# A change to a kernel

A Trainium2 kernel in Tile. Each change is traced through the code before it is run; then its result is given, and at the end why.

## The inputs

From the reference program:

~~~python
kernel_name = 'mk_prb_d2_jaxref_r8_9703f1'
~~~

The reference program's inputs, by name, type and shape:

~~~text
L0_attn_x: float32 [4, 256, 512]
L0_attn_Wq_d: float32 [512, 12]
L0_attn_bq_d: float32 [12]
L0_attn_W_qk: float32 [12, 128]
L0_attn_b_qk: float32 [128]
L0_attn_Wkv_d: float32 [512, 4]
L0_attn_bkv_d: float32 [4]
L0_attn_Wv_u: float32 [4, 512]
L0_attn_bv_u: float32 [512]
L0_attn_Wo: float32 [512, 512]
L0_attn_bo: float32 [512]
L0_ffn_W_gate: float16 [1792, 512]
L0_ffn_W_up: float16 [1792, 512]
L0_ffn_W_down: float16 [512, 1792]
L1_attn_in_proj_w: float32 [512, 2048]
L1_attn_conv_w: float32 [1024, 4]
L1_attn_conv_b: float32 [1024]
L1_attn_x_proj_w: float32 [64, 1024]
L1_attn_dt_proj_w: float32 [1024, 32]
L1_attn_dt_bias: float32 [1024]
L1_attn_A_log: float32 [1024, 16]
L1_attn_D_param: float32 [1024]
L1_attn_out_proj_w: float32 [512, 1024]
L1_attn_dt_ln_w: float32 [32]
L1_attn_B_ln_w: float32 [16]
L1_attn_C_ln_w: float32 [16]
L1_ffn_base_W: float32 [512, 512]
L1_ffn_router_W: float32 [8, 512]
L1_ffn_lora_A: float32 [8, 512, 16]
L1_ffn_lora_B: float32 [8, 16, 512]
~~~

## The kernel

This version passes the check below. Parts that the changes do not touch are left out, as marked.

~~~python
from contextlib import ExitStack
import concourse.bass as bass
import concourse.tile as tile
from concourse import mybir
from concourse._compat import with_exitstack
F16 = mybir.dt.float16
F32 = mybir.dt.float32
F32R = mybir.dt.float32r
AF = mybir.ActivationFunctionType
ALU = mybir.AluOpType
AX = mybir.AxisListType
PSUM = bass.MemoryType.PSUM
DRAM = bass.MemoryType.DRAM
P = 128
B, S, D = 4, 256, 512
T = B * S
NTB = T // P
HC = D // P
NH, KVL, QL = 32, 4, 12
M = 1792
MC = M // P
DIN, NST, KC, RK = 1024, 16, 4, 32
DC = DIN // P
NE, LR = 8, 16
NG = 4
NB = P // NG
LN_EPS = 1e-5
RMS_EPS = 1e-6
C_ID, C_REP, C_MK, C_MQ, C_REV, C_BLK, C_END = 0, 128, 256, 260, 264, 280, 344
V_CW, V_CB, V_DB, V_AL, V_D, V_END = 0, 4, 5, 6, 22, 23
# ... lines 31 to 55 left out
):
    nc = tc.nc
    mm = nc.tensor.matmul
    ctx.enter_context(tc.manual_schedule())
    keep = ctx.enter_context(tc.tile_pool(name="keep", bufs=1))
    x = keep.tile([P, NTB, D], F32, name="x")
    cst = keep.tile([P, C_END], F32, name="cst")
    def load_block(tb, eng):
        eng.dma_start(x[:, tb, :], x_d[tb * P : (tb + 1) * P, :])
    load_block(0, nc.scalar)
    nc.sync.dma_start(cst, cst_d)
    load_block(1, nc.scalar)
    load_block(2, nc.sync)
    load_block(3, nc.sync)
    ident = cst[:, C_ID : C_ID + P]
    rep = cst[:, C_REP : C_REP + P]
    eps = keep.tile([P, 3], F32, name="eps")
    nc.vector.memset(eps[:, 0:1], LN_EPS)
    nc.vector.memset(eps[:, 1:2], RMS_EPS)
    nc.vector.memset(eps[:, 2:3], -1.0)
    l0 = ctx.enter_context(ExitStack())
    psmm = ctx.enter_context(tc.tile_pool(name="psmm", bufs=3, space=PSUM))
    ps0 = ExitStack()
    pssc = ps0.enter_context(tc.tile_pool(name="pssc", bufs=2, space=PSUM))
    psav = ps0.enter_context(tc.tile_pool(name="psav", bufs=1, space=PSUM))
    att = ExitStack()
    ap1 = att.enter_context(tc.tile_pool(name="att", bufs=1, side="right"))
    wlat = ap1.tile([P, HC, 40], F32, name="wlat")
    nc.sync.dma_start(wlat[:, :, 0:32], wlat_d[:, :, 0:32])
    nc.sync.dma_start(wlat[:, :, 32:40], wlat_d[:, :, QL : QL + 8])
    wqk = ap1.tile([QL, 1 + 2 * P], F32, name="wqk")
    nc.sync.dma_start(wqk, wqk_d)
    blat = ap1.tile([P, 3], F32, name="blat")
    nc.sync.dma_start(blat, blat_d)
    mat = l0.enter_context(tc.tile_pool(name="mat", bufs=1))
    m_att = mat.tile([P, 2, D], F32, name="m_att")
    live = {}
    fold = ExitStack()
    make = fold.enter_context(tc.tile_pool(name="fold", bufs=1))
    bo = mat.tile([1, D + P], F32, name="bo")
    idh = ident.rearrange("p (g h r) -> p g h r", g=4, h=4)
    zq = make.tile([P, 4, 4 + P], F32, name="zq")
    nc.gpsimd.memset(zq, 0.0)
    zs = make.tile([40, 4, P], F32, name="zs")
    nc.gpsimd.memset(zs, 0.0)
    zz = make.tile([40, S], F32, name="zz")
    nc.gpsimd.memset(zz, 0.0)
    selq = ap1.tile([P, 4, 4 + P], F32R, name="selq")
    selk = ap1.tile([40, 4, P], F32R, name="selk")
    ks = ap1.tile([40, S], F32R, name="ks")
    mask = ap1.tile([P, 8], F32, name="mask")
    zk = ap1.tile([P, NTB, 56], F32, name="zk")
    nc.gpsimd.memset(zk, 0.0)
    mpl2 = []
    for i in range(2):
        t = ap1.tile([P, 2, 4, 32], F32, name=f"mpl{i}")
        nc.gpsimd.memset(t, 0.0)
        mpl2.append(t)
    def selections():
        zh = zq[:, :, 4:].rearrange("p g (h r) -> p g h r", h=4)
        for r in (0, 8):
            nc.gpsimd.tensor_copy(zh[:, :, :, r : r + 4], idh[:, :, :, 0:4])
        nc.gpsimd.tensor_copy(selq, zq)
        for h4 in range(4):
            for k in range(2):
                nc.gpsimd.tensor_copy(
                    zs[32 * k : 32 * k + 8, h4, 32 * h4 + 8 * k : 32 * h4 + 8 * k + 8].rearrange(
                        "p (a r) -> p a r", a=2
                    ),
                    ident[32 * k : 32 * k + 8, 32 * k : 32 * k + 4].unsqueeze(1)
                    .to_broadcast([8, 2, 4]),
                )
            nc.gpsimd.tensor_copy(
                zs[0:8, h4, 32 * h4 + 16 : 32 * h4 + 24], ident[0:8, 4:5].to_broadcast([8, 8])
            )
        nc.gpsimd.tensor_copy(selk, zs)
        nc.gpsimd.tensor_copy(ks, zz)
    def masks():
        nc.vector.tensor_reduce(
            mask, ident.rearrange("p (h r) -> p r h", h=4)[:, 16:24, :], AX.X, ALU.add
        )
        nc.vector.tensor_scalar_mul(mask, mask, -1.0)
    def fold_load():
        live["wvt"] = ffn.tile([P, 4, P], F32, tag="g", name="wvt", bufs=2)
        nc.sync.dma_start(live["wvt"], wvt_d)
        live["wo"] = ap1.tile([P, 4, D], F32, tag="pe", name="wo", bufs=2)
        nc.sync.dma_start(live["wo"], wo_d)
        nc.sync.dma_start(bo, bo_d)
    def fold_att(hf):
        wvt, wo = live["wvt"], live["wo"]
        pm = psmm.tile([P, D], F32, tag="mm", name="pm")
        for c in range(2):
            mm(pm, lhsT=wvt[:, 2 * hf + c, :], rhs=wo[:, 2 * hf + c, :],
               start=(c == 0), stop=(c == 1 and hf == 1))
        if hf == 0:
            mm(pm, lhsT=bo[:, D : D + P], rhs=bo[:, 0:D], start=False, stop=True)
        nc.scalar.copy(m_att[:, hf, :], pm)
    tok = {}
    def ln_begin(th):
        tok[th] = (
            ap1.tile([P, HC, 512], F32, tag="pe", name="xnT", bufs=2),
            tuple(ffn.tile([P, HC, 512], F32R, tag=f"x{n}", name=f"x{n}") for n in ("hi", "lo")),
            ap1.tile([P, 4, 2], F32, tag="ln_mv", name="mv"),
            ap1.tile([P, 4], F32, tag="ln_rs", name="rs"),
        )
    def ln_stats(th, i):
        mv = tok[th][2]
        st = ap1.tile([P, 6], F32, tag="ln_st", name="st", bufs=2)
        nc.vector.bn_stats(st, x[:, 4 * th + i, :])
        nc.vector.bn_aggr(mv[:, i, :], st)
    def ln_root(th, i, n):
        mv, rs = tok[th][2:]
        nc.scalar.activation(rs[:, i : i + n], mv[:, i : i + n, 1], AF.Sqrt, bias=eps[:, 0:1])
    def ln_scale(th, i, n):
        mv, rs = tok[th][2:]
        nc.vector.reciprocal(rs[:, i : i + n], rs[:, i : i + n])
        for k in range(i, i + n):
            xn = ap1.tile([P, D], F32, tag="ln_xn", name="xn", bufs=2)
            nc.vector.tensor_scalar(
                xn, x[:, 4 * th + k, :], mv[:, k, 0:1], rs[:, k : k + 1], ALU.subtract, ALU.mult
            )
            tok[th, k] = xn
    def ln_turn(th, i):
        xnT, (hi, lo) = tok[th][:2]
        pt = psmm.tile([P, HC, P], F32, tag="mm", name="pt")
        for hc in range(HC):
            nc.tensor.transpose(pt[:, hc, :], tok[th, i][:, hc * P : (hc + 1) * P], ident)
        w = slice(i * P, (i + 1) * P)
        nc.scalar.copy(hi[:, :, w], pt)
        nc.scalar.copy(xnT[:, :, w], pt)
        tok[th, i] = pt
    def ln_rest(th, i):
        hi, lo = tok[th][1]
        w = slice(i * P, (i + 1) * P)
        nc.vector.tensor_tensor(lo[:, :, w], tok[th, i], hi[:, :, w].bitcast(F32), ALU.subtract)
    qs, kms = {}, {}
    def latents(b):
        xnT = tok[b // 2][0][:, :, b % 2 * S : (b % 2 + 1) * S]
        pl = psmm.tile([P, 2, S], F32, tag="mm", name="pl")
        for hc in range(HC):
            mm(pl[:40, 0, :], lhsT=wlat[:, hc, :], rhs=xnT[:, hc, :],
               start=(hc == 0), stop=(hc == HC - 1))
        kT = ap1.tile([8, S], F32, tag="kT", name="kT")
        nc.scalar.activation(kT, pl[32:40, 0, :], AF.Identity, bias=blat[32:40, 2:3])
        nc.scalar.copy(ks[0:8, :], kT)
        nc.vector.tensor_tensor(ks[32:40, :], kT, ks[0:8, :].bitcast(F32), ALU.subtract)
        cq = ap1.tile([P, 512], F32, tag="rd", name="cq")[:QL, 0:S]
# ... lines 203 to 205 left out
        km = ap1.tile([P, 4, S], F32R, tag="km", name="km", bufs=2)
        for h in range(2):
            p = psmm.tile([P, 2, S], F32, tag="mm", name="pkm")
            for i in range(2):
                mm(p[:, i, :], lhsT=selk[:, 2 * h + i, :], rhs=ks, start=True, stop=True)
            (nc.scalar.copy if h else nc.vector.tensor_copy)(km[:, 2 * h : 2 * h + 2, :], p)
        kms[b] = km
        yield
        pq = psmm.tile([P, 2, S], F32, tag="mm", name="pq")
        q8 = ap1.tile([P, 2, S], F32, tag="q8", name="q8")
        for hf in range(2):
            mm(pq[:, hf, :], lhsT=wqk[:, 1 + hf * P : 1 + (hf + 1) * P], rhs=cq,
               start=True, stop=True)
        for hf in range(2):
            nc.vector.tensor_scalar(
                q8[:, hf, :], pq[:, hf, :], blat[:, hf : hf + 1], 1.0 / KVL**0.5,
                ALU.add, ALU.mult,
            )
        part = [ap1.tile([P, 2, S], F32R, tag=f"q{n}", name=f"q{n}") for n in ("hi", "lo")]
        nc.scalar.copy(part[0], q8)
        nc.vector.tensor_tensor(part[1], q8, part[0].bitcast(F32), ALU.subtract)
        yield
        pz = psmm.tile([P, 2, 8], F32, tag="mm", name="pz")
# ... lines 229 to 232 left out
        qg = ap1.tile([P, 4, 2, S], F32R, tag="qg", name="qg", bufs=2)
        qs[b] = qg
        for gq in range(4):
            p = psmm.tile([P, 2, S], F32, tag="mm", name="pqg")
            for hf in range(2):
                for k in range(2):
                    mm(p[:, hf, :], lhsT=selq[:, gq, 4 - 4 * k : 4 - 4 * k + P],
                       rhs=part[k][:, hf, :], start=(k == 0), stop=(k == 1))
            (nc.scalar.copy if gq % 2 else nc.vector.tensor_copy)(qg[:, gq], p)
            yield
    def scores_max(b, j):
        gq, hf, qb = j // 4, j // 2 % 2, j % 2
        sc = pssc.tile([P, 2, 512], F32, tag="sc", name="sc")
        for hp in range(2):
            mm(sc[:, hp, :], lhsT=qs[b][:, gq, hf, qb * P : (qb + 1) * P],
               rhs=kms[b][:, 2 * hp : 2 * hp + 2, :], start=True, stop=True)
        nc.vector.tensor_reduce(
            mpl2[b % 2][:, qb, :, 16 + 2 * gq + hf].rearrange("p (a i) -> p a i", a=2),
            sc.rearrange("p a (i k) -> p a i k", i=2), AX.X, ALU.max,
        )
    def put_max(b):
        pm = psmm.tile([P, S], F32, tag="mm", name="pmT")
# ... lines 255 to 267 left out
    def attend(b, k, t):
        c, h4 = k // 4, k % 4
        if t == 0:
            pes[b, k] = ap1.tile([P, 4, 512], F32, tag="pe", name="pe", bufs=2)
        sc = pssc.tile([P, 2, 512], F32, tag="sc", name="scT")
        for j in range(2):
            mm(sc[:, j, :], lhsT=kms[b][:, h4, c * P : (c + 1) * P], rhs=qs[b][:, 2 * t + j],
               start=True, stop=True)
        nc.scalar.activation(pes[b, k][:, 2 * t : 2 * t + 2, :], sc, AF.Exp)
    def weigh(b, k):
        c, h4 = k // 4, k % 4
        if k == 0:
            avs[b] = psav.tile([P, 2, S], F32, tag="av", name="av")
        for gq in range(4):
            mm(avs[b][32 * gq : 32 * gq + 32].rearrange("p a b -> p (a b)"),
               lhsT=zk[:, 2 * b + c, 24 - 8 * h4 : 56 - 8 * h4], rhs=pes[b, k][:, gq, :],
               start=(c == 0 and h4 == 0), stop=(c == 1 and h4 == 3))
    def normalize(b, ff):
        o8 = ap1.tile([P, 2, S], F32, tag="q8", name="o8")
        nc.scalar.copy(o8, avs[b])
        go(ff, 3)
        pd = psmm.tile([P, 2, S], F32, tag="mm", name="pden")
        mm(pd.rearrange("p a b -> p (a b)"), lhsT=rep, rhs=o8.rearrange("p a b -> p (a b)"),
           start=True, stop=True)
        rd = ap1.tile([P, 2, S], F32, tag="rd", name="rd")
# ... lines 293 to 302 left out
    NW = 2 * MC
    def load_w(i):
        if i < 2 * NW:
            t = ffn.tile([P, HC, P], F32R, tag="wgu", name="wgu", bufs=5)
            nc.gpsimd.dma_start(t, wgu_d[i % NW // 2, :, i % 2])
            wgus[i] = t
    def gate_up(th):
        hi, lo = hids[th]
        xs = tok[th][1]
        for m in range(MC):
            for k in range(2):
# ... lines 314 to 317 left out
                ps = psmm.tile([P, 512], F32, tag="mm", name="pg" if k == 0 else "pu")
# ... lines 319 to 324 left out
                if k == 0:
                    g = ffn.tile([P, 512], F32, tag="g", name="g", bufs=2)
# ... lines 327 to 333 left out
    def down(th, i):
        tb = 4 * th + i
        po = psmm.tile([P, D], F32, tag="mm", name="po")
# ... lines 337 to 340 left out
        for m in range(MC):
            for j in range(2):
                mm(po, lhsT=hids[th][j][:, m, i * P : (i + 1) * P], rhs=wd[:, m, :],
                   start=False, stop=(m == MC - 1 and j == 1))
            if m < MC - 1 or th:
                yield
        nc.vector.tensor_tensor(x[:, tb, :], x[:, tb, :], po, ALU.add)
        yield
    def go(gen, n=1000):
        for _ in range(n):
            if next(gen, 1) == 1:
                break
    def hidden(th):
        o8ns[th] = hid.tile([P, 2, 512], F32, tag="o8n", name="o8n")
        hids[th] = tuple(
            hid.tile([P, MC, 512], F32R, tag=f"h{n}", name=f"h{n}") for n in ("hi", "lo")
        )
    def attention(b, ff, after, first, step, side=()):
# ... lines 359 to 380 left out
    ffn = att.enter_context(tc.tile_pool(name="ffn", bufs=1, side="right"))
# ... lines 382 to 403 left out
    hid = l0.enter_context(tc.tile_pool(name="hid", bufs=1))
    wd = hid.tile([P, MC, D], F32R, name="wd")
# ... lines 406 to 412 left out
    for j in range(16):
        scores_max(0, j)
        if j in (4, 8):
            fold_att(j // 8)
            go(ff, 1)
        else:
            go(ff, 2 if j % 3 else 1)
        if j % 2 == 1:
            go(second, 1)
    go(second)
    attention(0, ff, True, 8, 4)
    attention(1, ff, False, 8, 2, [(ln_begin, 1)] + [(ln_stats, 1, i) for i in range(4)]
              + [(ln_root, 1, 0, 4), (ln_scale, 1, 0, 2)])
# ... lines 426 to 447 left out
    ff = gate_up(1)
    attention(2, ff, True, 10, 4)
    attention(3, ff, False, 10, 4)
    go(ff)
    att.close()
    ps0.close()
    w1 = ctx.enter_context(tc.tile_pool(name="w1", bufs=1, side="right"))
    psx = ctx.enter_context(tc.tile_pool(name="psx", bufs=1, space=PSUM))
    psy = ctx.enter_context(tc.tile_pool(name="psy", bufs=1, space=PSUM))
    psb = ctx.enter_context(tc.tile_pool(name="psb", bufs=1, space=PSUM))
    scr = ctx.enter_context(tc.tile_pool(name="scr", bufs=4, space=DRAM))
    HALF = DC // 2
    NP = DC // 2
    NU = NST // NG
    PER = DC * NU
    xns, xcs, nrms, dts, szs, crows = {}, {}, {}, {}, {}, {}
    def weights(d, c0):
        t = w1.tile([P, 2, HC, P], F32, tag="w_in", name="w_in", bufs=3)
        nc.sync.dma_start(t, d[:, c0 : c0 + 2])
        return t
    w_of = {}
    w_of["x", 0, 0] = weights(inx_d, 0)
    vec = w1.tile([P, DC, V_END], F32, name="vec")
    nc.sync.dma_start(vec, vec_d)
    w_of["x", 0, 1] = weights(inx_d, 2)
    xpw = w1.tile([P, DC, 64], F32, name="xpw")
    nc.sync.dma_start(xpw, xp_d)
    lnw = w1.tile([64, 1], F32, name="lnw")
    nc.sync.dma_start(lnw, lnw_d)
    dtw = w1.tile([RK, DIN], F32, name="dtw")
    nc.sync.dma_start(dtw, dtw_d)
    w_of["x", 0, 2] = weights(inx_d, 4)
    al = w1.tile([P, DC, NG, NST], F32, tag="u", name="al")
    for n in range(NG):
        for k in range(NG):
            nc.sync.dma_start(
                al[n * NB : (n + 1) * NB, :, k, :],
                vec_d[k * NB : (k + 1) * NB, :, V_AL : V_AL + NST],
            )
    aneg = w1.tile([P, DC, NG, NU], F32, name="aneg")
    stack = w1.tile([P, NB], F32, name="stack")
    bcsel = w1.tile([64, 2, NU, P], F32, name="bcsel")
    nc.vector.tensor_copy(
        bcsel.rearrange("p k g (n j) -> p (k g n) j", n=NG),
        ident[0:64, RK : RK + 2 * NST].unsqueeze(2).to_broadcast([64, 2 * NST, NB]),
    )
    nc.vector.tensor_reduce(stack, ident.rearrange("p (n j) -> p j n", n=NG), AX.X, ALU.add)
    dgs = w1.tile([P, DC, P], F32, name="dgs")
    pads = []
    for i in range(2):
        t = w1.tile([P, 2, KC - 1 + S], F32, name=f"pad{i}")
        nc.gpsimd.memset(t[:, :, 0 : KC - 1], 0.0)
        pads.append(t)
    decay = []
    def decay_tile(pool):
        t = pool.tile([P, NG, S], F32, name=f"decay{len(decay)}")
        nc.gpsimd.memset(t[:, :, 0:1], 0.0)
        decay.append(t)
    decay_tile(w1)
    ysum = psy.tile([P, S], F32, name="ysum")
    brow = [psb.tile([P, 2, S], F32, name=f"brow{i}") for i in range(2)]
    def odd(b):
        return act if b % 2 else w1
    def exp_set():
        nc.scalar.preload_act_table_set("natural_log_exp_and_others")
    def inv_root(out, v, e):
        nc.scalar.activation(out, v, AF.Ln, bias=e)
        nc.scalar.activation(out, out, AF.Exp, scale=-0.5)
    def norm_stats(b):
        mv = w1.tile([P, 2, 2], F32, tag="mv1", name="mv1", bufs=2)
        for i in range(2):
            st = w1.tile([P, 6], F32, tag="st1", name="st1", bufs=2)
            nc.vector.bn_stats(st, x[:, 2 * b + i, :])
            nc.vector.bn_aggr(mv[:, i, :], st)
        rs = w1.tile([P, 2], F32, tag="rsn", name="rsn", bufs=2)
        inv_root(rs, mv[:, :, 1], eps[:, 0:1])
        live["ln", b] = mv, rs
    def norm_scale(b):
        mv, rs = live["ln", b]
        sh = w1.tile([P, 2], F32, tag="sh1", name="sh1", bufs=2)
        nc.vector.scalar_tensor_tensor(sh, mv[:, :, 0], -1.0, rs, ALU.mult, ALU.mult)
        out = []
        for i in range(2):
            t = w1.tile([P, D], F32, tag="xnt", name="xnt", bufs=2)
            nc.scalar.activation(t, x[:, 2 * b + i, :], AF.Identity, bias=sh[:, i : i + 1],
                                 scale=rs[:, i : i + 1])
            out.append(t)
        live["xnt", b] = out
    def norm_turn(b, i):
        pt = psmm.tile([P, HC, P], F32, tag="mm", name="pt")
        for hc in range(HC):
            nc.tensor.transpose(pt[:, hc, :], live["xnt", b][i][:, hc * P : (hc + 1) * P], ident)
        live["pt", b, i] = pt
    def norm_copy(b, i):
        if i == 0:
            xns[b] = odd(b).tile([P, HC, S], F32, tag="xn1T", name="xn1T")
        nc.scalar.copy(xns[b][:, :, i * P : (i + 1) * P], live["pt", b, i])
    def px_mm(b, p, i):
        if i == 0:
            live["px", b, p] = psmm.tile([P, 2, S], F32, tag="mm", name="px")
        w, px = w_of["x", b, p], live["px", b, p]
        for hc in range(HC):
            mm(px[:, i, :], lhsT=w[:, i, hc, :], rhs=xns[b][:, hc, :],
               start=(hc == 0), stop=(hc == HC - 1))
    def conv_in(b, p):
        px = live["px", b, p]
        if p == 0:
            xcs[b] = (act if b % 3 else w1).tile([P, DC, S], F32, tag=f"xc{b % 3}", name="xc")
        nc.scalar.copy(pads[p % 2][:, :, KC - 1 :], px)
        for i in range(2):
            v = vec[:, 2 * p + i, :]
            nc.scalar.activation(xcs[b][:, 2 * p + 1, :] if i else px[:, 0, :], px[:, i, :],
                                 AF.Identity, bias=v[:, V_CB : V_CB + 1],
                                 scale=v[:, V_CW + KC - 1 : V_CW + KC])
        tp = w1.tile([P, KC - 1, S], F32, tag="tap", name="tap")
        for k in range(KC - 1):
            nc.scalar.activation(tp[:, k, :], pads[p % 2][:, 1, k : k + S], AF.Identity,
                                 scale=vec[:, 2 * p + 1, V_CW + k : V_CW + k + 1])
        live["tap"] = tp
    def conv_taps(b, p):
        px, c = live["px", b, p], 2 * p
        for k in range(KC - 1):
            nc.vector.scalar_tensor_tensor(
                px[:, 0, :] if k < KC - 2 else xcs[b][:, c, :], pads[p % 2][:, 0, k : k + S],
                vec[:, c, V_CW + k : V_CW + k + 1], px[:, 0, :], ALU.mult, ALU.add,
            )
        xc = xcs[b][:, c + 1, :]
        for k in range(KC - 1):
            nc.gpsimd.tensor_tensor(xc, xc, live["tap"][:, k, :], ALU.add)
    def conv_silu(b, z=None):
        nc.scalar.activation(xcs[b], xcs[b], AF.Silu)
        if z is not None:
            gate_silu(*z)
        else:
            exp_set()
    def pp_mm(b, h):
        if h == 0:
            live["pp"] = psmm.tile([P, 2, S], F32, tag="mm", name="pp")
        for c in range(h * HALF, (h + 1) * HALF):
            mm(live["pp"][:64, 0, :], lhsT=xpw[:, c, :], rhs=xcs[b][:, c, :],
               start=(c == 0), stop=(c == DC - 1))
    def pp_square(b):
        pp = live["pp"]
        sq = w1.tile([64, S], F32, tag="sq", name="sq")
        nc.scalar.activation(sq, pp[:64, 0, :], AF.Square)
        mm(pp[:64, 1, :], lhsT=cst[:64, C_BLK : C_BLK + 64], rhs=sq, start=True, stop=True)
        live["rs"] = w1.tile([64, S], F32, tag="sq", name="rs1")
        inv_root(live["rs"], pp[:64, 1, :], eps[:64, 1:2])
    def pp_norm(b):
        rs = live["rs"]
        nrms[b] = w1.tile([64, S], F32, tag="nrm", name="nrm")
        nc.vector.scalar_tensor_tensor(
            nrms[b], live["pp"][:64, 0, :], lnw[:, 0:1], rs, ALU.mult, ALU.mult
        )
    def b_rows(b, i):
        for g in (2 * i, 2 * i + 1):
            mm(brow[i][:, g % 2, :], lhsT=bcsel[:, 0, g, :], rhs=nrms[b], start=True, stop=True)
    def c_rows(b, i):
        pc = psmm.tile([P, 2, S], F32, tag="mm", name="pcr")
        for j in range(2):
            mm(pc[:, j, :], lhsT=bcsel[:, 1, 2 * i + j, :], rhs=nrms[b], start=True, stop=True)
        if i == 0:
            crows[b] = odd(b).tile([P, NU, S], F32, tag="cr", name="cr")
        nc.scalar.copy(crows[b][:, 2 * i : 2 * i + 2, :], pc)
    def step_in(b, h, q):
        if q == 0:
            dts[b, h] = odd(h).tile([P, HALF, S], F32, tag="dt", name="dt")
            live["u"] = w1.tile([P, HALF, S], F32, tag="u", name="u")
        pd = psmm.tile([P, 2, S], F32, tag="mm", name="pdt")
        for i in range(2):
            c = h * HALF + 2 * q + i
            mm(pd[:, i, :], lhsT=dtw[:, c * P : (c + 1) * P], rhs=nrms[b][0:RK, :],
               start=True, stop=True)
        for i in range(2):
            j = 2 * q + i
            db = vec[:, h * HALF + j, V_DB : V_DB + 1]
            nc.scalar.activation(live["u"][:, j, :], pd[:, i, :], AF.Abs, bias=db)
            nc.scalar.activation(dts[b, h][:, j, :], pd[:, i, :], AF.Relu, bias=db)
    def step_exp(b, h, q=slice(0, 4)):
        if q.start == 0:
            live["lw"] = w1.tile([P, HALF, S], F32, tag="lw", name="lw")
            live["e"] = w1.tile([P, HALF, S], F32, tag="e", name="e")
        u, w, e = (live[n][:, q, :] for n in ("u", "lw", "e"))
        nc.scalar.activation(u, u, AF.Exp, scale=-1.0)
        nc.scalar.activation(w, u, AF.Identity, bias=1.0)
        nc.scalar.activation(e, w, AF.Identity, bias=eps[:, 2:3])
        nc.scalar.activation(w, w, AF.Ln)
    def step_out(b, h, q, k):
        s = slice(2 * q, 2 * q + 2)
        e, dt = live["e"][:, s, :], dts[b, h][:, s, :]
        if k == 0:
            nc.gpsimd.tensor_tensor(e, live["u"][:, s, :], e, ALU.subtract)
        elif k == 1:
            nc.gpsimd.tensor_tensor(e, e, live["lw"][:, s, :], ALU.add)
        else:
            nc.gpsimd.tensor_tensor(dt, dt, e, ALU.add)
            send("dt", b, 2 * h + q, dt)
    def step_x(b, p):
        du = w1.tile([P, 2, S], F32, tag="xnt", name="du", bufs=2)
        q = 2 * (p % (NP // 2))
        nc.gpsimd.tensor_tensor(
            du, dts[b, p // (NP // 2)][:, q : q + 2, :], xcs[b][:, 2 * p : 2 * p + 2, :], ALU.mult
        )
        send("du", b, p, du)
    def send(n, b, p, t):
        live[n, b, p] = scr.tile([2, P, S], F32, tag=n, name=f"{n}d")
        nc.sync.dma_start(live[n, b, p].rearrange("c p t -> p c t"), t)
    def spread(n, b, c):
        t = w1.tile([P, NG, S], F32, tag=f"{n}s", name=f"{n}s", bufs=2)
        src = live[n, b, c // 2][c % 2].rearrange("(k j) t -> j k t", k=NG)
        for i in range(NG):
            nc.sync.dma_start(t[i * NB : (i + 1) * NB], src)
        live[n + "s", b, c] = t
    def pz_mm(b, p, i):
        if i == 0:
            live["pz", b, p] = psmm.tile([P, 2, S], F32, tag="mm", name="pz1")
        w, pz = w_of["z", b, p], live["pz", b, p]
        for hc in range(HC):
            mm(pz[:, i, :], lhsT=w[:, i, hc, :], rhs=xns[b][:, hc, :],
               start=(hc == 0), stop=(hc == HC - 1))
    def gate_silu(b, *ps):
        for p in ps:
            szs[b, p] = act.tile([P, 2, S], F32, tag="sz", name="sz", bufs=4)
            nc.scalar.activation(szs[b, p], live["pz", b, p], AF.Silu)
        exp_set()
    def decays(u):
        b, c, g = u // PER, u % PER // NU, u % NU
        da = decay[u % len(decay)]
        for k in range(NG):
            nc.scalar.activation(da[:, k, 1:], live["dts", b, c][:, k, 1:], AF.Exp,
                                 scale=aneg[:, c, k, g : g + 1])
    def scan_in(u):
        b, c, g = u // PER, u % PER // NU, u % NU
        bx = psx.tile([P, NG, S], F32, tag="bx", name="bx")
        nc.vector.tensor_tensor(
            bx, brow[g // 2][:, g % 2, :].unsqueeze(1).to_broadcast([P, NG, S]), live["dus", b, c], ALU.mult
        )
        live["bx"] = bx
    def scan(u, parts=1):
        b, c, g = u // PER, u % PER // NU, u % NU
        da, bx = decay[u % len(decay)], live["bx"]
        h = act.tile([P, NG, S], F32, tag="h", name="h", bufs=2)
        hc = act.tile([P, NG, S], F32, tag="hc", name="hc", bufs=3)
        for k in range(parts):
            n = slice(k * NG // parts, (k + 1) * NG // parts)
            nc.vector.tensor_tensor_scan(
                h[:, n].rearrange("p n t -> p (n t)"), da[:, n].rearrange("p n t -> p (n t)"),
                bx[:, n].rearrange("p n t -> p (n t)"), 0.0, ALU.mult, ALU.add,
            )
            nc.gpsimd.tensor_tensor(
                hc[:, n], h[:, n],
                crows[b][:, g, :].unsqueeze(1).to_broadcast([P, NG // parts, S]), ALU.mult,
            )
        live["hc", u] = hc
    def states_sum(u):
        b, c, g = u // PER, u % PER // NU, u % NU
        hc = live.pop(("hc", u))
        if g == 0:
            mm(ysum, lhsT=dgs[:, c, :], rhs=xcs[b][:, c, :], start=True, stop=False)
        for k in range(NG):
            mm(ysum[k * NB : (k + 1) * NB, :], lhsT=stack, rhs=hc[:, k, :],
               start=False, stop=(g == NU - 1))
    def close_chunk(b, c):
        nc.vector.tensor_tensor(
            xcs[b][:, c, :], ysum, szs[b, c // 2][:, c % 2, :], ALU.mult
        )
    def router(b, i):
        if i == 0:
            live["ml"] = act.tile([P, 2, NE + P], F32, tag="ml", name="ml")
        pr = psmm.tile([P, NE + P], F32, tag="mm", name="pr")
        for hc in range(HC):
            mm(pr, lhsT=xns[b][:, hc, i * P : (i + 1) * P], rhs=rl[:, hc, :],
               start=(hc == 0), stop=(hc == HC - 1))
        nc.scalar.copy(live["ml"][:, i, :], pr)
    m1 = w1.tile([P, 2], F32, name="m1")
    b2 = w1.tile([P, 2], F32, name="b2")
    ex = w1.tile([P, 2, NE], F32, name="ex")
    sel2 = w1.tile([P, 2, NE], F32, name="sel2")
    rev = cst[:, C_REV : C_REV + 2 * NE].rearrange("p (i e) -> p i e", e=NE)
    def over(v):
        return v.unsqueeze(2).to_broadcast([P, 2, NE])
    def first_of(out, tmp, val, top):
        nc.vector.tensor_reduce(top, val, AX.X, ALU.max)
        nc.vector.tensor_tensor(tmp, val, over(top), ALU.is_equal)
        nc.vector.tensor_tensor(tmp, tmp, rev, ALU.mult)
        nc.vector.tensor_reduce(m1, tmp, AX.X, ALU.max)
        nc.vector.tensor_tensor(out, tmp, over(m1), ALU.is_equal)
    def route_exp(b):
        lg = live["ml"][:, :, 0:NE]
        nc.vector.tensor_reduce(m1, lg, AX.X, ALU.max)
        nc.vector.tensor_tensor(ex, lg, over(m1), ALU.subtract)
        nc.scalar.activation(ex, ex, AF.Exp)
    def route(b):
        w = psx.tile([P, NG, S], F32, tag="bx", name="w")
        m2 = w[:, 0, 0:2]
        sel, best, tmp = (
            w[:, k, 0 : 2 * NE].rearrange("p (i e) -> p i e", e=NE) for k in (1, 2, 3)
        )
        first_of(sel, sel, ex, m2)
        nc.vector.scalar_tensor_tensor(best, sel, -4.0, ex, ALU.mult, ALU.add)
        first_of(sel2, tmp, best, b2)
        nc.vector.tensor_tensor(sel, sel, sel2, ALU.add)
        nc.vector.tensor_tensor(sel, sel, ex, ALU.mult)
        nc.vector.tensor_tensor(m2, m2, b2, ALU.add)
        nc.vector.reciprocal(b2, m2)
        nc.vector.scalar_tensor_tensor(sel, sel, 2.0, over(b2), ALU.mult, ALU.mult)
        mid = act.tile([P, 2, NE, LR], F32, tag="mid", name="mid")
        for i in range(2):
            nc.vector.tensor_tensor(
                mid[:, i], live["ml"][:, i, NE:].rearrange("p (e r) -> p e r", r=LR),
                sel[:, i, :].unsqueeze(2).to_broadcast([P, NE, LR]), ALU.mult,
            )
        live["mid"] = mid
    def expert_turn(b):
        pt = psmm.tile([P, S], F32, tag="mm", name="pt1")
        for i in range(2):
            nc.tensor.transpose(
                pt[:, i * P : (i + 1) * P], live["mid"][:, i].rearrange("p e r -> p (e r)"), ident
            )
        live["mt"] = act.tile([P, S], F32, tag="mt", name="mt")
        nc.scalar.copy(live["mt"], pt)
    def dense(b, i, k):
        if k == 0:
            live["po", b, i] = psmm.tile([P, D], F32, tag="mm", name="po1")
        for hc in (2 * k, 2 * k + 1):
            mm(live["po", b, i], lhsT=xns[b][:, hc, i * P : (i + 1) * P], rhs=bw[:, hc, :],
               start=(hc == 0), stop=False)
    def expert_out(b, i):
        mm(live["po", b, i], lhsT=live["mt"][:, i * P : (i + 1) * P], rhs=lb,
           start=False, stop=False)
    def out_mm(b, i, c):
        mm(live["po", b, i], lhsT=xcs[b][:, c, i * P : (i + 1) * P], rhs=ow[:, c, :],
           start=False, stop=(c == DC - 1))
    def out_x(b, i):
        tb = 2 * b + i
        nc.vector.tensor_tensor(x[:, tb, :], x[:, tb, :], live.pop(("po", b, i)), ALU.add)
        nc.sync.dma_start(out_d[tb * P : (tb + 1) * P, :], x[:, tb, :])
    def load_x(b, p):
        w_of["x", b, p] = weights(inx_d, 2 * p)
    def load_z(b, p):
        w_of["z", b, p] = weights(inz_d, 2 * p)
# ... lines 789 to 797 left out
    for p in range(NP):
# ... lines 799 to 802 left out
        if p == 0:
            load_x(0, 3)
            for c in range(DC):
                nc.gpsimd.tensor_scalar(
                    dgs[:, c, :], ident, vec[:, c, V_D : V_D + 1], 1.0, ALU.mult, ALU.mult
                )
        elif p < 3:
# ... lines 810 to 812 left out
    go(ff, 14)
    for n in range(NG):
        w = slice(n * NB, (n + 1) * NB)
        nc.scalar.activation(
            aneg[w], al[w].rearrange("p c k (g n) -> p c k g n", n=NG)[:, :, :, :, n], AF.Exp
        )
    nc.gpsimd.tensor_scalar(aneg, aneg, -1.0, 1.0, ALU.mult, ALU.mult)
    pp_mm(0, 0)
    pp_mm(0, 1)
# ... lines 822 to 824 left out
    for q in range(2):
        step_in(0, 0, q)
        step_exp(0, 0, slice(2 * q, 2 * q + 2))
        for k in range(3):
            step_out(0, 0, q, k)
        step_x(0, q)
        spread("dt", 0, q)
        spread("du", 0, q)
    b_rows(0, 0)
    c_rows(0, 0)
    go(ff, 4 * (MC + 2) - 35)
    scan_in(0)
    l0.close()
    act = ctx.enter_context(tc.tile_pool(name="act", bufs=1))
    decay_tile(act)
    decay_tile(act)
    bw = act.tile([P, HC, D], F32, name="bw")
    rl = act.tile([P, HC, NE + P], F32, name="rl")
    lb = act.tile([P, D], F32, name="lb")
    ow = act.tile([P, DC, D], F32, name="ow")
# ... lines 845 to 849 left out
    def put(b, s, f, *a):
        at.setdefault(b * PER + s, []).append((f, a))
    def put_late(b, s, f, *a):
        late_at.setdefault(b * PER + s, []).append((f, a))
    for b in range(B):
        nxt = b + 1
        if b:
            put(b, 0, b_rows, b, 1)
            put(b, 0, spread, "du", b, 1)
            for c in range(DC):
                put(b, c // 2, out_mm, b - 1, 1, c)
            put(b, 5, out_x, b - 1, 1)
            put(b, 4, dense, b - 1, 0, 0)
            put(b, 5, dense, b - 1, 0, 1)
# ... lines 864 to 866 left out
            put(b, 15, out_x, b - 1, 0)
        else:
            for p in range(2):
                for i in range(2):
                    put(b, 2 * p + i, pz_mm, b, p, i)
        put(b, 0 if b else 4, gate_silu, b, 0, 1)
        put(b, 1, step_in, b, 1, 0)
        put(b, 2, step_in, b, 1, 1)
        put(b, 3, step_exp, b, 1)
        for q in range(2):
            for k in range(3):
                put(b, 5 + 3 * q + k, step_out, b, 1, q, k)
        for p in (2, 3):
# ... lines 880 to 890 left out
        if nxt < B:
# ... lines 892 to 909 left out
            put(b, 22, step_in, nxt, 0, 1)
            put(b, 22, c_rows, nxt, 0)
            put(b, 23, step_exp, nxt, 0)
            put(b, 23, c_rows, nxt, 1)
            for q in range(2):
                for k in range(3):
# ... lines 916 to 919 left out
            put(b, 30, step_x, nxt, 1)
            put(b, 30, b_rows, nxt, 0)
            put(b, 31, spread, "dt", nxt, 1)
            put(b, 23, load_z, nxt, 0)
            put(b, 25, load_z, nxt, 1)
            for k, u in enumerate((27, 28, 29, 31)):
                put(b, u, pz_mm, nxt, k // 2, k % 2)
            put(b, 16, router, b, 0)
            put(b, 20, router, b, 1)
            put(b, 22, route_exp, b)
            put(b, 23, route, b)
            put(b, 24, expert_turn, b)
            put(b, 25, dense, b, 1, 0)
            put(b, 26, dense, b, 1, 1)
            put(b, 27, expert_out, b, 1)
        else:
            put(b, 6, router, b, 0)
            put(b, 7, router, b, 1)
            put(b, 9, route_exp, b)
            put(b, 10, route, b)
            put(b, 12, expert_turn, b)
            put(b, 17, dense, b, 0, 0)
            put(b, 18, dense, b, 0, 1)
            put(b, 18, expert_out, b, 0)
            put(b, 20, dense, b, 1, 0)
            put(b, 21, dense, b, 1, 1)
            put(b, 21, expert_out, b, 1)
    total = B * PER
    late = []
    decays(0)
    decays(1)
    b_rows(0, 1)
    c_rows(0, 1)
    for u in range(total + 2):
        if u + 2 < total:
            decays(u + 2)
        for f, a in at.get(u, ()):
            f(*a)
        if u < total:
            if u:
                scan_in(u)
        last = u - 2
        if last >= 0 and last % NU == NU - 1:
            c = last % PER // NU
            close_chunk(last // PER, c)
            if last // PER == B - 1:
                late.append(c)
        if u < total:
            scan(u, 1 if u < total - 1 else 4)
            if u == 0:
                go(ff)
        for f, a in late_at.get(u, ()):
            f(*a)
        if late and u >= total - PER + 22:
            c = late.pop(0)
            for i in range(2):
                out_mm(B - 1, i, c)
        if 1 <= u <= total:
            states_sum(u - 1)
    for i in range(2):
        for c in late:
            out_mm(B - 1, i, c)
        out_x(B - 1, i)
def _layout(i):
    import numpy as np
    def f32(shape):
        return np.zeros(shape, np.float32)
    def chunked(w, n=P):
        return w.reshape(-1, n, w.shape[1]).transpose(1, 0, 2)
    row = np.arange(P)
    hh, r, h4 = row // 8, row % 8, (row // 8) % 4
# ... lines 991 to 996 left out
    cst[:, C_REV : C_REV + 2 * NE] = np.tile(np.arange(NE, 0, -1), 2)[None, :]
# ... lines 998 to 1027 left out
    )
    lora_a = i["L1_ffn_lora_A"].transpose(1, 0, 2).reshape(D, NE * LR)
    return {
        "x": i["L0_attn_x"].reshape(T, D),
        "cst": cst,
# ... lines 1033 to 1050 left out
        "rl": chunked(np.concatenate([i["L1_ffn_router_W"].T, lora_a], axis=1)),
        "lb": i["L1_ffn_lora_B"].reshape(NE * LR, D),
    }
def kernel(**inputs):
# ... lines 1055 to 1060 left out
    for name, a in laid.items():
        a = np.ascontiguousarray(a)
        arrays[f"in_{name}"] = a
        args.append(
            nc.dram_tensor(f"in_{name}", a.shape, mybir.dt.from_np(a.dtype), kind="ExternalInput").ap()
        )
    args.append(nc.dram_tensor("out_0", (T, D), F32, kind="ExternalOutput").ap())
    with tile.TileContext(nc) as tc:
        block_kernel(tc, *args)
    r = run_bass_kernel_spmd(nc, [arrays], core_ids=[0])
    return r.results[0]["out_0"].reshape(B, S, D)
~~~

## The check

Each version is built for the chip and then run in the instruction-level simulator with its race detector on. The run must end, and the outputs must be finite and agree with the reference within bounds. A version can fail by a data race, a semaphore race, a deadlock, NaN or inf, wrong values, a read of memory that it has not written, or a refusal by the build. The simulator fills memory that was never written with NaN and refuses most reads of bytes that still belong to an earlier tile. Tile gives a tile its slot at its first write; tiles of one tag take their slots in the order in which the code first writes them, while other ready work may be reordered; a deadlock over slots is found when the kernel is built.

## Change 1, to the kernel above

~~~diff
--- before.py
+++ after.py
@@ -69,10 +69,12 @@
     load_block(3, nc.sync)
     ident = cst[:, C_ID : C_ID + P]
     rep = cst[:, C_REP : C_REP + P]
-    eps = keep.tile([P, 3], F32, name="eps")
+    eps = keep.tile([P, 5], F32, name="eps")
     nc.vector.memset(eps[:, 0:1], LN_EPS)
     nc.vector.memset(eps[:, 1:2], RMS_EPS)
     nc.vector.memset(eps[:, 2:3], -1.0)
+    nc.vector.memset(eps[:, 3:5], 0.0)
+    zero = eps[:, 3:5]
     l0 = ctx.enter_context(ExitStack())
     psmm = ctx.enter_context(tc.tile_pool(name="psmm", bufs=3, space=PSUM))
     ps0 = ExitStack()
@@ -504,8 +506,10 @@
         nc.gpsimd.memset(t[:, :, 0:1], 0.0)
         decay.append(t)
     decay_tile(w1)
-    ysum = psy.tile([P, S], F32, name="ysum")
     brow = [psb.tile([P, 2, S], F32, name=f"brow{i}") for i in range(2)]
+    ysum = brow[1][:, 1, :]
+    dhalf = psy.tile([P, 2, S], F32, name="dhalf")
+    nc.vector.memset(dhalf[:, :, 0:1], 0.0)
     def odd(b):
         return act if b % 2 else w1
     def exp_set():
@@ -600,15 +604,21 @@
             nrms[b], live["pp"][:64, 0, :], lnw[:, 0:1], rs, ALU.mult, ALU.mult
         )
     def b_rows(b, i):
-        for g in (2 * i, 2 * i + 1):
+        for g in ((0, 1), (2,))[i]:
             mm(brow[i][:, g % 2, :], lhsT=bcsel[:, 0, g, :], rhs=nrms[b], start=True, stop=True)
     def c_rows(b, i):
         pc = psmm.tile([P, 2, S], F32, tag="mm", name="pcr")
-        for j in range(2):
-            mm(pc[:, j, :], lhsT=bcsel[:, 1, 2 * i + j, :], rhs=nrms[b], start=True, stop=True)
+        n = 1 if i == 2 else 2
+        for j in range(n):
+            mm(pc[:, j, :], lhsT=bcsel[:, 0, NU - 1, :] if i == 2 else bcsel[:, 1, 2 * i + j, :],
+               rhs=nrms[b], start=True, stop=True)
         if i == 0:
             crows[b] = odd(b).tile([P, NU, S], F32, tag="cr", name="cr")
-        nc.scalar.copy(crows[b][:, 2 * i : 2 * i + 2, :], pc)
+        if i == 2:
+            live["b3"] = w1.tile([P, S], F32, tag="b3", name="b3")
+            nc.scalar.copy(live["b3"], pc[:, 0, :])
+        else:
+            nc.scalar.copy(crows[b][:, 2 * i : 2 * i + 2, :], pc)
     def step_in(b, h, q):
         if q == 0:
             dts[b, h] = odd(h).tile([P, HALF, S], F32, tag="dt", name="dt")
@@ -667,38 +677,66 @@
                start=(hc == 0), stop=(hc == HC - 1))
     def gate_silu(b, *ps):
         for p in ps:
-            szs[b, p] = act.tile([P, 2, S], F32, tag="sz", name="sz", bufs=4)
+            szs[b, p] = act.tile([P, 2, S], F32, tag="sz", name="sz", bufs=3)
             nc.scalar.activation(szs[b, p], live["pz", b, p], AF.Silu)
         exp_set()
-    def decays(u):
-        b, c, g = u // PER, u % PER // NU, u % NU
-        da = decay[u % len(decay)]
-        for k in range(NG):
-            nc.scalar.activation(da[:, k, 1:], live["dts", b, c][:, k, 1:], AF.Exp,
-                                 scale=aneg[:, c, k, g : g + 1])
+    def place(u):
+        return u // PER, u % PER // NU, u % NU
+    def apart(u):
+        return u % NU == NU - 1
+    def decays(u, half=0):
+        b, c, g = place(u)
+        da = decay[g] if g < NU - 1 else dhalf
+        if half:
+            da = live["bx"] = psx.tile([P, NG, S], F32, tag="bx", name="dlast")[:, 0:2]
+            nc.scalar.copy(da[:, :, 0:1], zero.unsqueeze(2))
+        for k in range(NG) if g < NU - 1 else range(2):
+            nc.scalar.activation(da[:, k, 1:], live["dts", b, c][:, k + 2 * half, 1:], AF.Exp,
+                                 scale=aneg[:, c, k + 2 * half, g : g + 1])
     def scan_in(u):
-        b, c, g = u // PER, u % PER // NU, u % NU
+        b, c, g = place(u)
+        if apart(u):
+            bx = live["bx", u] = act.tile([P, NG, S], F32, tag="bxs", name="bxs")
+            nc.gpsimd.tensor_tensor(
+                bx, live["b3"].unsqueeze(1).to_broadcast([P, NG, S]), live["dus", b, c],
+                ALU.mult,
+            )
+            return
         bx = psx.tile([P, NG, S], F32, tag="bx", name="bx")
         nc.vector.tensor_tensor(
             bx, brow[g // 2][:, g % 2, :].unsqueeze(1).to_broadcast([P, NG, S]), live["dus", b, c], ALU.mult
         )
         live["bx"] = bx
-    def scan(u, parts=1):
-        b, c, g = u // PER, u % PER // NU, u % NU
-        da, bx = decay[u % len(decay)], live["bx"]
-        h = act.tile([P, NG, S], F32, tag="h", name="h", bufs=2)
-        hc = act.tile([P, NG, S], F32, tag="hc", name="hc", bufs=3)
+    def recur(h, da, bx):
+        nc.vector.tensor_tensor_scan(
+            h.rearrange("p n t -> p (n t)"), da.rearrange("p n t -> p (n t)"),
+            bx.rearrange("p n t -> p (n t)"), 0.0, ALU.mult, ALU.add,
+        )
+    def outputs(u, n):
+        b, c, g = place(u)
+        hc, h = live["hc", u], live["h"]
+        nc.gpsimd.tensor_tensor(
+            hc[:, n], h[:, n],
+            crows[b][:, g, :].unsqueeze(1).to_broadcast([P, n.stop - n.start, S]), ALU.mult,
+        )
+    def scan(u, half=0, parts=1):
+        if not half:
+            live["h"] = act.tile([P, NG, S], F32, tag="h", name="h", bufs=2)
+            live["hc", u] = act.tile([P, NG, S], F32, tag="hc", name="hc", bufs=3)
+        h = live["h"]
+        if not apart(u):
+            recur(h, decay[u % NU], live["bx"])
+            outputs(u, slice(0, NG))
+            return
+        da, bx = live["bx"] if half else dhalf, live["bx", u]
         for k in range(parts):
-            n = slice(k * NG // parts, (k + 1) * NG // parts)
-            nc.vector.tensor_tensor_scan(
-                h[:, n].rearrange("p n t -> p (n t)"), da[:, n].rearrange("p n t -> p (n t)"),
-                bx[:, n].rearrange("p n t -> p (n t)"), 0.0, ALU.mult, ALU.add,
-            )
-            nc.gpsimd.tensor_tensor(
-                hc[:, n], h[:, n],
-                crows[b][:, g, :].unsqueeze(1).to_broadcast([P, NG // parts, S]), ALU.mult,
-            )
-        live["hc", u] = hc
+            n = slice(k * 2 // parts, (k + 1) * 2 // parts)
+            m = slice(n.start + 2 * half, n.stop + 2 * half)
+            recur(h[:, m], da[:, n], bx[:, m])
+            if parts > 1:
+                outputs(u, m)
+        if half and parts == 1:
+            outputs(u, slice(0, NG))
     def states_sum(u):
         b, c, g = u // PER, u % PER // NU, u % NU
         hc = live.pop(("hc", u))
@@ -751,7 +789,7 @@
         nc.vector.tensor_tensor(m2, m2, b2, ALU.add)
         nc.vector.reciprocal(b2, m2)
         nc.vector.scalar_tensor_tensor(sel, sel, 2.0, over(b2), ALU.mult, ALU.mult)
-        mid = act.tile([P, 2, NE, LR], F32, tag="mid", name="mid")
+        mid = act.tile([P, 2, NE, LR], F32, tag="mt", name="mid")
         for i in range(2):
             nc.vector.tensor_tensor(
                 mid[:, i], live["ml"][:, i, NE:].rearrange("p (e r) -> p e r", r=LR),
@@ -854,7 +892,7 @@
     for b in range(B):
         nxt = b + 1
         if b:
-            put(b, 0, b_rows, b, 1)
+            put(b, 1, b_rows, b, 1)
             put(b, 0, spread, "du", b, 1)
             for c in range(DC):
                 put(b, c // 2, out_mm, b - 1, 1, c)
@@ -870,6 +908,8 @@
                 for i in range(2):
                     put(b, 2 * p + i, pz_mm, b, p, i)
         put(b, 0 if b else 4, gate_silu, b, 0, 1)
+        if b:
+            put(b, 0, c_rows, b, 2)
         put(b, 1, step_in, b, 1, 0)
         put(b, 2, step_in, b, 1, 1)
         put(b, 3, step_exp, b, 1)
@@ -927,8 +967,8 @@
             put(b, 16, router, b, 0)
             put(b, 20, router, b, 1)
             put(b, 22, route_exp, b)
-            put(b, 23, route, b)
-            put(b, 24, expert_turn, b)
+            put(b, 24, route, b)
+            put(b, 25, expert_turn, b)
             put(b, 25, dense, b, 1, 0)
             put(b, 26, dense, b, 1, 1)
             put(b, 27, expert_out, b, 1)
@@ -945,19 +985,28 @@
             put(b, 21, dense, b, 1, 1)
             put(b, 21, expert_out, b, 1)
     total = B * PER
-    late = []
+    late, held = [], []
     decays(0)
     decays(1)
     b_rows(0, 1)
     c_rows(0, 1)
+    c_rows(0, 2)
     for u in range(total + 2):
+        parts = 1 if u < total - 1 else 2
+        if u < total and apart(u):
+            decays(u, 1)
+            scan(u, 0, parts)
         if u + 2 < total:
             decays(u + 2)
         for f, a in at.get(u, ()):
             f(*a)
-        if u < total:
-            if u:
-                scan_in(u)
+        if u and u < total and not apart(u):
+            scan_in(u)
+        if u + 2 < total and apart(u + 2):
+            scan_in(u + 2)
+        for v in held:
+            states_sum(v)
+        held = []
         last = u - 2
         if last >= 0 and last % NU == NU - 1:
             c = last % PER // NU
@@ -965,7 +1014,7 @@
             if last // PER == B - 1:
                 late.append(c)
         if u < total:
-            scan(u, 1 if u < total - 1 else 4)
+            scan(u, apart(u), parts)
             if u == 0:
                 go(ff)
         for f, a in late_at.get(u, ()):
@@ -975,7 +1024,10 @@
             for i in range(2):
                 out_mm(B - 1, i, c)
         if 1 <= u <= total:
-            states_sum(u - 1)
+            if (u + 1) % NU == 2 and u < total:
+                held.append(u - 1)
+            else:
+                states_sum(u - 1)
     for i in range(2):
         for c in late:
             out_mm(B - 1, i, c)
~~~

### Trace

1. Hunks in order.
- `eps` grows to [P,5]; `zero = eps[:, 3:5]` is memset on VectorE.
- `ysum` becomes `brow[1][:, 1, :]`; new PSUM tile `dhalf` [P,2,S] in `psy`, column 0 memset.
- `b_rows(b,1)` writes g=2 only; `c_rows(b,2)` puts B row 3 into SBUF tile `b3` (pool `w1`).
- Tag `sz` goes from 4 bufs to 3.
- `decays`: g<3 uses `decay[g]`; g=3 uses `dhalf` (k 0,1) and `dlast` (tag `bx`, `psx`, k 2,3).
- `scan_in` for g=3 runs on GpSimd into `bxs` (pool `act`); `scan` splits into `recur` and `outputs`.
- `mid` moves to tag `mt`.
- Schedule: `b_rows(b,1)` at slot 1, `c_rows(b,2)` at slot 0, `route` at 24, `expert_turn` at 25.
- Main loop: new order, with a `held` list for `states_sum`.

2. PSUM banks. `psmm` 3, `psx` [P,4,256] fp32 = 4096 B = 2 banks, `psy` `dhalf` 2048 B = 1, `psb` 2. The total is 8, as before. SBUF: `b3` +1024 B, `bxs` +4096, `sz` −2048, `mid` merged −1024; net about +2 KiB. The total is not formed here.

3. Operand legality. The GpSimd `scan_in` reads `b3` and `dus` and writes `bxs`, all SBUF. For g<3, `recur` takes `decay` (SBUF) and `bx` (PSUM); for g=3, `dhalf` or `dlast` (PSUM) and `bxs` (SBUF). That is one PSUM tensor input each, the limit for VectorE in the Trainium skill, page "PSUM — Partial Sum Buffer". `nc.scalar.copy(da[:, :, 0:1], zero.unsqueeze(2))` is [P,2,1] on both sides, fp32, and `zero` is written at kernel start.

4. Does `ysum` in brow[1]'s bank lose its accumulate bits? The same page states that a start matmul clears the written-bits of the whole bank, not the data. The group of chunk c: g=0 is held (`(u + 1) % NU == 2` at u=4c+1) and issued at u=4c+2, g=1 at the end of 4c+2, g=2 at 4c+3, g=3 at the end of 4c+4. For the last chunk of batch b−1, g=3 (v=32b−1) is issued at the end of u=32b. `b_rows(b,1)` now runs at u=32b+1, after that stop, and the next `start=True` comes at 32b+2. The move to slot 1 closes it. The start on `ysum` leaves `brow[1][:,0,:]` data intact, and nothing accumulates there.

5. Is `ysum` read before its restart? `close_chunk` fires when `last % NU == 3`, u=4c+5; the next chunk's start is issued at u=4c+6 from `held`. For b=0, `b_rows(0,1)` precedes the loop, and the first start is at u=2. `brow[1][:,0]` of batch b is first read by `scan_in(32b+2)`, after its write at 32b+1; the old value was last read at 32b−2. At u=128=total, `states_sum(127)` runs, and u=129 closes chunk 7.

6. Decay buffers. `decays(u+2)` writes `decay[g]` at trip u; its last reader `scan(u-2)` is two trips earlier. `dhalf` for v=3 is written at u=1, read by `scan(3,0)` at the top of u=3, rewritten at u=5. Half 1 pairs `da[:, 0:2]` = k 2,3 with `bx[:, 2:4]` and `h[:, 2:4]`, and column 0 is zero in both tiles, so the recurrence resets per k. The last trip with `parts=2` gives m = 0:1, 1:2, 2:3, 3:4, which covers all four rows.

7. Early reads. `scan_in(u+2)` at u=32b+1 reads `b3`, written at u=32b, and `live["dus", b, c]` for the chunk in progress, spread before u=4c. The old `b3` was last read at u=32b−3. `decays(u,1)` at u=4c+3 reads `dts` of chunk c two trips later than the old code did; the spread tile is a separate object, so the data stays its own. Most spread slots lie in lines left out.

8. Tag `bx`, one slot. Per chunk: `bx` at u=4c, 4c+1, 4c+2, `dlast` at 4c+3, each read by a scan in the same trip. `route` at slot 24 allocates `w` in the `at` list, after `scan(23,1)` released `dlast` and before `scan_in(24)`. At the old slot 23 it would have fallen between `dlast` and its reader. For the last batch, slot 10 is not apart, and `w` precedes `scan_in(10)`. No cycle arises on this tag.

9. Tag `sz` with 3 slots. `gate_silu(b,0,1)` at u=32b allocates two tiles. sz(b−1,3) is read until `close_chunk` of chunk 7 at u=32b+1; sz(b−1,2) is free from chunk 5's close at u=25. Three live tiles fit three slots. The later allocations are in lines left out.

10. Tag `mt`, one slot (`act` has `bufs=1`, no override). `mid` is written in `route`, read by the transposes in `expert_turn`, and `mt` is then written by `nc.scalar.copy(live["mt"], pt)`. `pt` is PSUM, so `mid` is released after the transposes and `mt` can take the slot. The next question: does `mid` of batch b wait for readers of `mt` of b−1? `expert_out(b,1)` is at slot 27. `expert_out(b-1,0)` is not printed (lines 864 to 866), but it feeds `po` before `put(b, 15, out_x, b - 1, 0)`, hence before slot 15. For b<3, `route` at 24 is later.

11. The last batch. `route(3)` is at slot 10, while `out_x(2,0)` is at slot 15. `dense(b-1,0,1)` sits at slot 5; the printed pattern elsewhere puts `expert_out` in the same slot as the second `dense` or the one after (18/18, 21/21, 26/27). In the passing code `expert_turn(3)` at slot 12 already needs `mt(2)` released; the change tightens this to slot 10. The deciding line is left out, so no fault is shown here.

12. Slot 25 order: `expert_turn` then `dense(b,1,0)`, both taking `mm` slots. Formerly `pt1` lived at 24; now at 25 it is released by its ScalarE copy in the same trip. `c_rows(b,2)` adds one short-lived `pcr` at slot 0. Live then: `po(b-1,1)` and the two `pz` tiles from slots 27 to 31, three slots. `gate_silu(b,0,1)` is put before `c_rows(b,2)` in the list and releases both `pz` tiles, so `pcr` gets a slot. For b=0, `c_rows(0,2)` precedes the loop and any `pz_mm`.

13. Bank sharing across engines. `states_sum` writes brow[1]'s bank from TensorE while `scan_in(4c+2)` reads `brow[1][:,0]` on VectorE. Both are one tile, and Tile serializes same-bank pairs of two engines within a tensor. `dlast` lies in the first bank of the `bx` slot: ScalarE writes, then `recur` reads, an ordinary read-after-write on one tile.

14. Weighing. No certain fault follows from the printed lines. The riskiest new access is the `start=True` matmul of `b_rows(b,1)` in the bank of `ysum`, closed by `put(b, 1, b_rows, b, 1)`. Residual risks, ranked: SBUF space growing by about 2 KiB, then slot cycles on `mt` or `sz` in unprinted lines. The forecast is a pass.

Verdict before the run: it passes the check (chance of passing: 66 in 100).

### Result

The version passed the check. It also gave the right result on a Trainium2 chip.

## Why change 1 passed

A near version read memory that it had not written, or went out of bounds:

~~~text
RuntimeError: Attempt to read data for psum tensor dlast_2757 (id: 273) accessed memory that's potentially conflicting with
  - bx_2742 (line 705, id: 272)
~~~

From that version to this one:

~~~diff
--- before.py
+++ after.py
@@ -70,10 +70,10 @@
     ident = cst[:, C_ID : C_ID + P]
     rep = cst[:, C_REP : C_REP + P]
-    eps = keep.tile([P, 4], F32, name="eps")
+    eps = keep.tile([P, 5], F32, name="eps")
     nc.vector.memset(eps[:, 0:1], LN_EPS)
     nc.vector.memset(eps[:, 1:2], RMS_EPS)
     nc.vector.memset(eps[:, 2:3], -1.0)
-    nc.vector.memset(eps[:, 3:4], 0.0)
-    zero = eps[:, 3:4]
+    nc.vector.memset(eps[:, 3:5], 0.0)
+    zero = eps[:, 3:5]
     l0 = ctx.enter_context(ExitStack())
     psmm = ctx.enter_context(tc.tile_pool(name="psmm", bufs=3, space=PSUM))
@@ -690,5 +690,5 @@
         if half:
             da = live["bx"] = psx.tile([P, NG, S], F32, tag="bx", name="dlast")[:, 0:2]
-            nc.scalar.copy(da[:, 1, 0:1], zero)
+            nc.scalar.copy(da[:, :, 0:1], zero.unsqueeze(2))
         for k in range(NG) if g < NU - 1 else range(2):
             nc.scalar.activation(da[:, k, 1:], live["dts", b, c][:, k + 2 * half, 1:], AF.Exp,
~~~

The fragile place is `dlast`, a fresh tile in the one-slot tag `bx`. The Exp activations write only `da[:, k, 1:]`, while `recur` reads `da.rearrange("p n t -> p (n t)")`, all 2 × 256 columns. Column 0 of both rows therefore needs its own writer on every allocation, and `nc.scalar.copy(da[:, :, 0:1], zero.unsqueeze(2))` is that writer; `eps` has five columns so that `zero` is [P,2].

The near version had `nc.scalar.copy(da[:, 1, 0:1], zero)`. Row 1 was reset, but `da[:, 0, 0]` was never written under the name `dlast`. The message names `dlast_2757` against `bx_2742`, an earlier tile of that slot; the reader is likely `recur` in `scan` with `half` set. The rule is the check's: most reads of bytes that still belong to an earlier tile are refused, this one too, even though that element likely only multiplies the initial 0.0. What the chip does with the near version: not run.

The original kernel was safe because `decay_tile` memsets `t[:, :, 0:1]` once on tiles that never share a slot; `dhalf` gets the same one-time memset. The other tight place, `ysum` sharing a bank with `brow[1][:, 0]`, is closed by `put(b, 1, b_rows, b, 1)`: the Trainium skill, page "PSUM — Partial Sum Buffer", says a first matmul clears the written-bits of its whole bank.

The trace in hindsight. Steps 3 and 6 decided it: the [P,2,1] copy was checked and column 0 found zero in both tiles. Step 14 ranked the `ysum` bank riskiest, while the near run failed on `dlast` coverage.

Step 12 is right in "the two `pz` tiles from slots 27 to 31, three slots": at slot 0 `po(b-1,0)` is not yet allocated. In step 11, "26/27" only suggested a slot for `expert_out(b-1,0)`, which was a guess.

Steps 7, 9, 10 and 11 rested on left-out lines, and step 2 had no SBUF total. The pass settles those doubts: space suffices, and no slot cycle exists on `mt` or `sz`.

To carry over. When a persistent tile with a one-time memset is replaced by a tile allocated anew in a shared tag, list every element that the reader's access pattern covers and find a writer for each under the new tile's name, the reset column of every row included.
